# A change to a kernel

A Trainium2 kernel in Tile for eight cores. Each change is traced through the code before it is run; then its result is given, and at the end why.

## The inputs

From the reference program:

~~~python
kernel_name = 'mk_flamingo_gated_d2_seqx_r8_33f818'
~~~

The reference program's inputs, by name, type and shape, before any split over the cores:

~~~text
x: bfloat16 [64, 64, 128]
ctx_1024: bfloat16 [64, 64, 128]
g_xattn: bfloat16 [2]
g_ffn: bfloat16 [2]
L0_xattn_Wg: bfloat16 [128, 8]
L0_xattn_bg: bfloat16 [8]
L0_xattn_W1: bfloat16 [8, 128, 512]
L0_xattn_b1: bfloat16 [8, 512]
L0_xattn_W2: bfloat16 [8, 512, 128]
L0_xattn_b2: bfloat16 [8, 128]
L0_ffn_gate_w: bfloat16 [32, 128]
L0_ffn_gate_bias: bfloat16 [32]
L0_ffn_w_gate: bfloat16 [32, 64, 128]
L0_ffn_w_up: bfloat16 [32, 64, 128]
L0_ffn_w_down: bfloat16 [32, 128, 64]
L0_ffn_sh_gate: bfloat16 [128, 128]
L0_ffn_sh_up: bfloat16 [128, 128]
L0_ffn_sh_down: bfloat16 [128, 128]
L1_xattn_W_Q: bfloat16 [128, 128]
L1_xattn_b_Q: bfloat16 [128]
L1_xattn_W_K: bfloat16 [128, 128]
L1_xattn_b_K: bfloat16 [128]
L1_xattn_W_V: bfloat16 [128, 128]
L1_xattn_b_V: bfloat16 [128]
L1_xattn_W_O: bfloat16 [128, 128]
L1_xattn_b_O: bfloat16 [128]
L1_ffn_W1: bfloat16 [512, 128]
L1_ffn_b1: bfloat16 [512]
L1_ffn_W2: bfloat16 [128, 512]
L1_ffn_b2: bfloat16 [128]
~~~

## The kernel

This version passes the check below. Parts that the changes do not touch are left out, as marked.

~~~python
import contextlib
import concourse.bass as bass
import concourse.tile as tile
from concourse import mybir
from concourse.kernels.custom_comms.mesh import tile_mesh_allgather_device
BF = mybir.dt.bfloat16
HF = mybir.dt.float16
F32 = mybir.dt.float32
ALU = mybir.AluOpType
ACT = mybir.ActivationFunctionType
AX = mybir.AxisListType
GROUPS = [list(range(8))]
BIG = 3.0e38
NH = 2
TH = 2
HT = 256
LEAD = 6000.0
TICK, PHASE = 3413.0, 1850.0
PLA, PLB = "CCCCCCCC", "CCCCCCCC"
LEADG = 3000.0
LEAD3 = 0.0
LEAD4 = 0.0
NM = 4
NB = 4
class Bank:
    def __init__(self, vid, shadow, steps=()):
        self.vid, self.shadow, self.steps = vid, shadow, steps
    def _step(self, method, *args, **kw):
        return Bank(self.vid, getattr(self.shadow, method)(*args, **kw), self.steps + ((method, args, kw),))
    def __getitem__(self, key):
        return self._step("__getitem__", key)
    def __getattr__(self, name):
        if name in ("rearrange", "bitcast", "unsqueeze", "broadcast_to"):
            return lambda *args, **kw: self._step(name, *args, **kw)
        return getattr(self.shadow, name)
    def real(self, bank):
        for method, args, kw in self.steps:
            bank = getattr(bank, method)(*args, **kw)
        return bank
class Engine:
    def __init__(self, sched, name, eng):
        self.sched, self.name = sched, name
    def __getattr__(self, method):
        def call(*args, **kw):
            self.sched.add([(self.name, method)], args, kw)
        return call
class Schedule:
    LAT = {"PE": 200, "DVE": 130, "ACT": 140, "POOL": 90, "SP": 60}
    SELF = {"PE": 0, "DVE": 127, "ACT": 110, "POOL": 101, "SP": 0}
    TABLE = {"Silu": "silu", "Exp": "exp", "Gelu": "gelu"}
    def __init__(self, engines):
        self.engines = engines
        self.ops, self.hist, self.nv, self.kind, self.lead, self.parts = [], {}, 0, {}, 0.0, None
    def bank(self, shadow, kind):
        self.nv += 1
        self.kind[self.nv] = kind
        return Bank(self.nv, shadow)
# ... lines 58 to 61 left out
        row = 1
# ... lines 63 to 103 left out
    @contextlib.contextmanager
    def fuse(self):
        self.parts = []
        yield
        parts, self.parts = self.parts, None
        self.record(parts)
    def add(self, alts, args, kw):
        alts = [(x[0], x[1], x[2] if len(x) > 2 else kw) for x in alts]
        if self.parts is not None:
            self.parts.append((alts, args))
        else:
            self.record([(alts, args)])
    def record(self, parts):
# ... lines 117 to 119 left out
        for alts, args in parts:
# ... lines 121 to 148 left out
            else:
                for e, m, k in alts:
                    x = op["alts"].setdefault(e, [0, []])
                    x[0] = max(x[0], self.cost(e, m, k, w + r))
                    x[1].append((m, args, k))
            if eng == "PE":
                op["weight"] += kw["out"].free_size() * kw["lhsT" if "lhsT" in kw else "in_"].partition_size() / 128
            acc = method == "matmul" and not kw["start"]
            for ap, wr in [(a, False) for a in r] + [(a, True) for a in w]:
                b = self.box(ap)
                if method == "matmul" and wr and kw["start"]:
                    b = (b[0] // 32 * 32, -(-b[1] // 32) * 32, 0, 1 << 20)
                vid = getattr(ap, "vid", None)
                if vid:
                    op["vids"].add(vid)
                me.append((vid or ap.tensor.name, b, wr, acc and wr))
        pe = op["eng"] == "PE"
        for name, b, wr, ac in me:
            for j, b2, wr2, ac2 in self.hist.get(name, []):
                bank = name in self.kind and (self.ops[j]["eng"] == "PE") != pe
                if (wr or wr2) and not (ac and ac2) and b[0] < b2[1] and b2[0] < b[1] and (bank or (b[2] < b2[3] and b2[2] < b[3])):
                    op["pred"][j] = True
        for name, b, wr, ac in me:
            self.hist.setdefault(name, []).append((i, b, wr, ac))
        self.ops.append(op)
    def lat(self, a, ea, eb):
        if a["dma"]:
            return 900
        return self.SELF[ea] if ea == eb else self.LAT[ea]
    def run(self, banks, pools):
# ... lines 179 to 181 left out
        for op in ops:
            for j in op["pred"]:
                succ[j].append(op["i"])
            for v in op["vids"]:
                uses[v] = uses.get(v, 0) + 1
# ... lines 187 to 197 left out
        for op in ops:
            if not left[op["i"]]:
                for e in op["alts"]:
                    avail[e].append(op["i"])
        dma_free = hw_free = 0.0
        table = None
        order = []
        held, idle, place = {}, {b: 0.0 for b in range(len(banks))}, {}
        count = {}
        lane, nd = [0.0] * 8, 0
        def claim(i):
            need = [v for v in ops[i]["vids"] if v not in place]
            if not need:
                return 0.0, []
            allowed, keep = pools[self.kind[need[0]]]
            can = sorted((idle[b], b) for b in allowed if b in idle)
            if len(can) < len(need) + keep:
                return None
            return can[len(need) - 1][0], list(zip(need, [b for _, b in can]))
        while len(order) < len(ops):
            best = None
            for e, lst in avail.items():
                cand, short = [], []
                for i in lst:
                    cl = claim(i)
                    if cl is None:
                        short.append(i)
                        continue
                    t = max(free[e], ready[i], cl[0])
                    if ops[i]["table"] and ops[i]["table"] != table:
                        t += 1283
                    alts = ops[i]["alts"]
                    if len(alts) > 1:
                        mine = t + alts[e][0]
                        if any(max(free[x] + sum(ops[j]["alts"][x][0] for j in avail[x] if prio[j] > prio[i] and ready[j] <= t and (x == "DVE" or len(ops[j]["alts"]) == 1)),
                                   ready[i]) + alts[x][0] < mine for x in alts if x != e):
                            continue
                    cand.append((t, i, cl[1]))
                if short:
                    top = max(short, key=lambda i: prio[i])
# ... lines 238 to 245 left out
            op = ops[i]
            if op["table"]:
                table = op["table"]
            for x in op["alts"]:
                avail[x].remove(i)
# ... lines 251 to 258 left out
            free[e] = end = t + dur
            if op["dma"] and e == "POOL":
                free[e] = t + 510
                end = max(dma_free, t + 1500) + op["dma"] + 3000
# ... lines 263 to 274 left out
            for v in op["vids"]:
                uses[v] -= 1
                held[v] = max(held.get(v, 0.0), end + self.LAT[e])
                if not uses[v]:
                    idle[place[v]] = held[v]
            order.append(i)
            for k in succ[i]:
                left[k] -= 1
                if not left[k]:
                    for x in ops[k]["alts"]:
                        avail[x].append(k)
                    ready[k] = max((ops[j]["end"] + 0 for j in ops[k]["pred"] if "end" in ops[j]), default=0.0)
                ready[k] = max(ready[k], end + self.lat(op, e, ops[k]["eng"]))
            op["end"] = end
        real = lambda a: a.real(banks[place[a.vid]][:]) if isinstance(a, Bank) else a
# ... lines 290 to 294 left out
def input_shard_spec():
    ax = ("core_a", "core_b", "hbm")
    return {"x": (ax, None, None), "ctx_1024": (ax, None, None)}
def kernel(tc, ins, outs):
# ... lines 299 to 301 left out
    with contextlib.ExitStack() as st:
        cst = st.enter_context(tc.sbuf_pool(name="cst", bufs=1))
        pp = st.enter_context(tc.psum_pool(name="pp", bufs=1))
        banks = [pp.tile([128, 512], F32, name="ps%d" % i, tag="ps%d" % i) for i in range(8)]
        turn = {}
        sch = Schedule({"DVE": nc.vector, "ACT": nc.scalar, "POOL": nc.gpsimd, "PE": nc.tensor, "SP": nc.sync})
        V, S, G, PE, SP = [Engine(sch, n, e) for n, e in sch.engines.items()]
        def bank(kind, dt=F32):
            b = sch.bank(banks[0][:], kind)
            return b if dt == F32 else b.bitcast(dt)
        big = bigt = lambda dt=F32: bank("big", dt)
        sm = lambda dt=F32: bank("sm", dt)
        ya = lambda: bank("ya")
        def yacc():
            return ya()[:, 0:HT].rearrange("p (t d) -> p t d", d=128)
        def c(shape, dt, name):
            return cst.tile(shape, dt, name=name, tag=name)
        works = {}
        def w(shape, dt, name, bufs=2):
            k = turn.get(name, 0)
            turn[name] = k + 1
            key = "%s_%d" % (name, k % bufs)
            if key not in works:
                works[key] = c(shape, dt, key)
            return works[key]
        man = contextlib.ExitStack()
        man.enter_context(tc.manual_schedule(engines=None))
# ... lines 329 to 335 left out
        brow = c([1, 4, 128], BF, "brow")
        SP.dma_start(out=brow[0:1, 0, 0:8], in_=ins["L0_xattn_bg"].unsqueeze(0))
        w1 = c([128, 8, 512], BF, "w1")
        w1p = c([128, 8, 512], HF, "w1p")
        for g in range(4):
            SP.dma_start(out=w1[:, 2 * g:2 * g + 2, :], in_=ins["L0_xattn_W1"][2 * g:2 * g + 2].rearrange("e d f -> d e f"))
        G.dma_start(out=w1p[127:128, :, :], in_=ins["L0_xattn_b1"].unsqueeze(0))
        kx = c([128, NH * NB, 2, 2, 64], HF, "kx")
        vb = c([128, 64, 2, 9], HF, "vb")
        selc = c([128, 2, 2], F32, "selc")
        msc = c([128, 4], F32, "msc")
# ... lines 347 to 349 left out
        bqe = c([1, 2, 4, 2, 16], BF, "bqe")
        nmx = [c([128, 2, 4, 32], HF, "nmx%d" % h) for h in range(NH)]
        onesl = c([1, 512], BF, "onesl")
        onesrow = c([1, 128], BF, "onesrow")
        def make_identity_(t):
            V.memset(t[:], 0.0)
            G.affine_select(out=t[:], in_=t[:], compare_op=ALU.not_equal, fill=1.0, base=0, pattern=[[-1, 128]], channel_multiplier=1)
        dummy = c([128, 2], F32, "dummy")
        V.memset(dummy[:], 0.0)
        warm = c([128, 512], HF, "warm")
        V.memset(warm[:].bitcast(F32), 0.0)
        V.memset(onesrow[:], 1.0)
        V.memset(onesl[:], 1.0)
        V.memset(bke[:], 0.0)
        V.memset(bqe[:], 0.0)
        S.activation(out=dummy[:, 1:2], in_=dummy[:, 0:1], func=ACT.Silu)
        ident = c([128, 128], BF, "ident")
        make_identity_(ident)
        tm = c([128, 128], BF, "tm")
        G.affine_select(out=tm[:], in_=ident[:], compare_op=ALU.not_equal, fill=-1.0, base=-127, pattern=[[0, 128]], channel_multiplier=1)
        identh = c([128, 128], HF, "identh")
        make_identity_(identh)
        mhalf = c([128, TH], F32, "mhalf")
        V.memset(mhalf[:], -0.5)
# ... lines 374 to 397 left out
        for wT, n in ((wgT, "w_gate"), (wuT, "w_up")):
            flip(wT[:, 0:2048].unsqueeze(1), ins["L0_ffn_" + n].rearrange("e i d -> (e i) d"))
        for wT, m in ((wgT, "sh_gate"), (wuT, "sh_up")):
            flip(wT[:, 2048:2176].unsqueeze(1), ins["L0_ffn_" + m])
        flip(wdT[:, 16:17, :], ins["L0_ffn_sh_down"])
        f1r = c([128, 512], BF, "f1r")
        flip(f1r[:].unsqueeze(1), ins["L1_ffn_W1"])
        f2r = c([128, 512], BF, "f2r")
        flip(f2r[:].rearrange("p (c e) -> p c e", c=4), ins["L1_ffn_W2"])
        def wd_prep():
            for k in range(4):
                G.tensor_copy(out=wdc[:, 4 * k:4 * k + 4, :], in_=wdn[:].rearrange("p (q c) -> p c q", c=16)[:, 4 * k:4 * k + 4, :])
            flip(wdT[:, 0:16, :], wdc[:].rearrange("p c q -> p (c q)"))
        wd_prep()
        def small_loads():
            G.dma_start(out=g_s[:, 0:2], in_=ins["g_xattn"].partition_broadcast(128))
            G.dma_start(out=gw_s[0:32, :], in_=ins["L0_ffn_gate_w"])
            G.dma_start(out=g_s[:, 2:4], in_=ins["g_ffn"].partition_broadcast(128))
            G.dma_start(out=gb_s[:], in_=ins["L0_ffn_gate_bias"].partition_broadcast(128))
            G.dma_start(out=gw_s[32:36, :], in_=ins["L1_ffn_b1"].rearrange("(c p) -> c p", p=128))
            for be, n in ((bke, "b_K"), (bqe, "b_Q")):
                for e in range(2):
                    G.dma_start(out=be[0:1, e, :, 0, :], in_=ins["L1_xattn_" + n].rearrange("(g e c) -> e g c", g=4, e=2)[e].unsqueeze(0))
            for i, n in ((3, "xattn_b_V"), (1, "xattn_b_O"), (2, "ffn_b2")):
                G.dma_start(out=brow[0:1, i, :], in_=ins["L1_" + n].unsqueeze(0))
        small_loads()
        ev_dve = lambda o, i: V.tensor_copy(out=o, in_=i)
        ev_act = lambda o, i: S.copy(out=o, in_=i)
        ev_any = lambda o, i: sch.add([("DVE", "tensor_copy"), ("ACT", "copy")], (), dict(out=o, in_=i))
        ev_q = lambda o, i, b: sch.add([("DVE", "tensor_scalar", dict(out=o, in0=i, scalar1=b, scalar2=None, op0=ALU.add)),
                                        ("ACT", "activation", dict(out=o, in_=i, func=ACT.Identity, bias=b))], (), None)
        ev_k = lambda o, i, m, b: sch.add([("ACT", "activation", dict(out=o, in_=i, func=ACT.Identity, scale=m, bias=b)),
                                           ("DVE", "tensor_scalar", dict(out=o, in0=i, scalar1=m, scalar2=b, op0=ALU.mult, op1=ALU.add))], (), None)
        mult = lambda **kw: sch.add([("DVE", "tensor_tensor"), ("POOL", "tensor_tensor")], (), dict(op=ALU.mult, **kw))
        NT = NH * TH
        wps = ya()
        def keep_warm(n):
            for _ in range(n):
                PE.matmul(out=wps[:], lhsT=warm[:, 0:128], rhs=warm[:], start=True, stop=True)
# ... lines 437 to 440 left out
        lnk = [0]
        def ln_stats(src, pieces=False):
            stt = stp[lnk[0] % 4]
            lnk[0] += 1
            mv = w([128, TH, 2], F32, "bnmv", 3)
            rs = w([128, TH], F32, "bnrs", 3)
            for t in range(TH):
                V.bn_stats(out=stt[:, t, 0:6], in_=src[:, t, :])
            for t in range(TH):
                V.bn_aggr(out=mv[:, t, :], in_=stt[:, t, :])
            G.tensor_tensor(out=rs[:], in0=mv[:, :, 1], in1=mhalf[:], op=ALU.pow)
            return mv, rs
        def ln_norm(src, st_, one=False):
            mv, rs = st_
            xh = w([128, TH, 128], HF, "xh")
            for t in range(TH):
                V.tensor_scalar(out=xh[:, t, :], in0=src[:, t, :], scalar1=mv[:, t, 0:1], scalar2=rs[:, t:t + 1],
                                                                                    op0=ALU.subtract, op1=ALU.mult)
            if one:
                V.memset(xh[:, :, 127:128], 1.0)
            return xh
        def tpose(srcs, get=None):
            dt = srcs[0].dtype
            idt = ident if dt == BF else identh
            p = (get or sm)(dt)
            pv = p[:].rearrange("p (n m) -> p n m", m=128)
            k, m = srcs[0].shape
            for i, s_ in enumerate(srcs):
                PE.transpose(out=pv[0:m, i, 0:k], in_=s_, identity=idt[0:k, 0:k])
            return pv[0:m, 0:len(srcs), 0:k]
        def ln_T(xh, get=None):
            return tpose([xh[:, t, :] for t in range(TH)], get)
        def ln_ev(ps, nm, ev):
            xT = w([128, TH, 128], HF, "xT" + nm)
            ev(xT[:], ps)
            return xT[:].rearrange("p t m -> p (t m)")
# ... lines 477 to 480 left out
        for t in range(NT):
            PE.matmul(out=lgv[:, t, :], lhsT=ctxT[:, 0, HT * (t // TH) + t % TH:HT * (t // TH + 1):2], rhs=wg_s[:], start=True, stop=False)
            PE.matmul(out=lgv[:, t, :], lhsT=onesrow[:], rhs=brow[0:1, 0, 0:8], start=False, stop=True)
        xh1 = [None, None]
        xh1[0] = ln_norm(x_s[:, 0, :, :], st1[0], True)
        def fold(e):
            p = big()
            PE.matmul(out=p[:], lhsT=tm[:], rhs=w1[:, e, :], start=True, stop=True)
            ev_any(w1p[0:127, e, :], p[0:127, :])
        lg = c([128, NT, 8], F32, "lg")
        V.tensor_copy(out=lg[:], in_=lgv)
# ... lines 492 to 494 left out
        V.tensor_copy(out=m8b[:, :, 0:2], in_=m8[:, :, 0:2])
        sm2 = c([128, NT], F32, "sm2")
        V.tensor_tensor(out=sm2[:], in0=m8[:, :, 0], in1=m8[:, :, 1], op=ALU.add)
        ex = c([128, NT, 8], F32, "ex")
        V.scalar_tensor_tensor(out=ex[:], in0=sm2[:].unsqueeze(2).broadcast_to([128, NT, 8]), scalar=-0.5, in1=lg[:], op0=ALU.mult, op1=ALU.add)
        S.activation(out=ex[:], in_=ex[:], func=ACT.Tanh)
        lgr = c([128, NT, 8], F32, "lgr")
        for t in range(NT):
            V.match_replace(out=lgr[:, t, :], in_to_replace=m8b[:, t, :], in_values=lg[:, t, :], imm_value=-BIG)
        msk = c([128, NT, 8], F32, "msk")
        V.tensor_tensor(out=msk[:], in0=lg[:], in1=lgr[:], op=ALU.not_equal)
        V.scalar_tensor_tensor(out=msk[:], in0=ex[:], scalar=1.0, in1=msk[:], op0=ALU.add, op1=ALU.mult)
        xT1 = [None, None]
        p = ln_T(xh1[0])
        xT1[0] = ln_ev(p, "1", ev_dve)
        c1r = c([128, NT, 8, 16], HF, "c1r")
        V.tensor_scalar(out=c1r[:], in0=msk[:].unsqueeze(3).broadcast_to([128, NT, 8, 16]), scalar1=0.5, scalar2=None, op0=ALU.mult)
        cb1 = c([128, NT, 128], HF, "cb1")
        p = tpose([c1r[:, t, :, :].rearrange("p e r -> p (e r)") for t in range(NT)])
        ev_any(cb1[:], p)
        for e in range(8):
            fold(e)
        xh1[1] = ln_norm(x_s[:, 1, :, :], st1[1], True)
        p = ln_T(xh1[1])
        xT1[1] = ln_ev(p, "1", ev_any)
        keep_warm(1)
        tg = c([128, 4], F32, "tg")
        G.memset(wke[:], 0.0)
        G.memset(wqe[:], 0.0)
        for h in range(NH):
            G.memset(nmx[h][:], 0.0)
        sv_ = selc[:].rearrange("p e h -> p (e h)")
        G.tensor_tensor(out=sv_, in0=ident[:, 16:20], in1=ident[:, 52:56], op=ALU.add)
        G.tensor_tensor(out=sv_, in0=sv_, in1=ident[:, 88:92], op=ALU.add)
        G.tensor_tensor(out=sv_, in0=sv_, in1=ident[:, 124:128], op=ALU.add)
        G.memset(vb[:], 0.0)
        for hh in range(2):
            G.memset(vb[64 * hh:64 * hh + 64, :, hh, 8:9], 1.0)
        w1f = w1p[:].rearrange("p e f -> p (e f)")
        def table(func, after, lead=1e6):
            sch.lead = lead
            S.activation(out=dummy[:, 1:2], in_=after, func=func)
            sch.lead = 0.0
        every = [c([128, 8, TH * 128], BF, "every%d" % h) for h in range(NH)]
        x1 = c([128, NH, TH, 128], F32, "x1")
        def moe1(h, plan):
            yv = yacc()
            cb = cb1[:, h * TH:(h + 1) * TH, :].rearrange("p t m -> p (t m)").unsqueeze(1).broadcast_to([128, 2, HT])
            pend = []
            def second():
                q, hs = pend.pop(0)
                for f in range(2):
                    for t in range(TH):
                        PE.matmul(out=yv[:, t, :], lhsT=hs[:, f, t * 128:(t + 1) * 128], rhs=w2[:, 2 * q + f, :], start=False,
                                  stop=(q == 15 and f == 1), skip_group_check=True)
            fin = []
            def finish():
                a, b = fin.pop(0)
                mult(out=a[:], in0=b[:], in1=cb)
            for q in range(16):
                hp = big()
                hv = hp[:].rearrange("p (f t) -> p f t", f=2)
                for f in range(2):
                    PE.matmul(out=hv[:, f, :], lhsT=w1f[:, 2 * q + f::32], rhs=xT1[h], start=True, stop=True)
                if q == 1:
                    for t in range(TH):
                        PE.matmul(out=yv[:, t, :], lhsT=cb1[:, h * TH + t, :], rhs=b2r[:], start=(t == 0), stop=False, skip_group_check=True)
                hs = w([128, 2, HT], HF, "hs", 16)
                old = len(fin)
                if plan[q] == "D":
                    V.scalar_tensor_tensor(out=hs[:], in0=hv, scalar=0.0, in1=cb, op0=ALU.max, op1=ALU.mult)
                else:
                    hr = w([128, 2, HT], HF, "hr", 12)
                    S.activation(out=hr[:], in_=hv, func=ACT.Relu)
                    if True:
                        fin.append((hs, hr))
                yield
                if old:
                    finish()
                pend.append((q, hs))
                if len(pend) > 4:
                    second()
# ... lines 577 to 583 left out
            for t in range(TH):
                if h == 1 and t == 1:
                    for k in range(NH):
                        G.tensor_copy(out=every[k][:, 0, 0:2], in_=x1[:, 1, 0, 0:2])
                V.scalar_tensor_tensor(out=x1[:, h, t, :], in0=yv[:, t, :], scalar=tg[:, 0:1], in1=x_s[:, h, t, :], op0=ALU.mult, op1=ALU.add)
        x2 = c([128, NH, TH, 128], F32, "x2")
        gwT = c([128, 36], BF, "gwT")
        def prep2():
            ev_act(gwT[:].unsqueeze(1), tpose([gw_s[:]], bigt))
            yield
        gbh = c([128, 32], F32, "gbh")
        V.tensor_scalar(out=gbh[:], in0=gb_s[:], scalar1=0.5, scalar2=None, op0=ALU.add)
        def gate2(h, out):
# ... lines 597 to 610 left out
            for t in range(TH):
                PE.matmul(out=lv[:, t, :], lhsT=xT[:, t * 128:(t + 1) * 128], rhs=gwT[:, 0:32], start=True, stop=True)
            out.append(xT)
            yield
            sc = w([128, TH, 32], F32, "sc")
            S.activation(out=sc[:], in_=lv, func=ACT.Tanh, scale=0.5)
            yield
            sb = w([128, TH, 32], F32, "sb")
            V.scalar_tensor_tensor(out=sb[:], in0=sc[:], scalar=0.5, in1=gbh[:].unsqueeze(1).broadcast_to([128, TH, 32]), op0=ALU.mult, op1=ALU.add)
            V.tensor_scalar(out=sc[:], in0=sc[:], scalar1=0.5, scalar2=0.5, op0=ALU.mult, op1=ALU.add)
            yield
            sv = sb[:].rearrange("p t (g a b) -> p (t g) a b", a=2, b=2)
            NG = TH * 8
# ... lines 624 to 651 left out
            V.tensor_tensor(out=mk[:].rearrange("p t (g a) -> p (t g) a", a=4), in0=sb[:].rearrange("p t (g a) -> p (t g) a", a=4),
                            in1=gr[:].rearrange("p t g -> p (t g)").unsqueeze(2).broadcast_to([128, NG, 4]), op=ALU.mult)
            yield
            e8 = w([128, TH, 8], F32, "e8")
# ... lines 656 to 663 left out
            yield
            V.tensor_tensor(out=er[:], in0=er[:], in1=sc[:], op=ALU.mult)
            yield
            s2 = w([128, TH], F32, "s2")
            V.tensor_reduce(out=s2[:], in_=er[:], axis=AX.X, op=ALU.add)
            yield
            V.tensor_scalar(out=s2[:], in0=s2[:], scalar1=1e-20, scalar2=0.4, op0=ALU.add, op1=ALU.mult)
            yield
            V.reciprocal(out=s2[:], in_=s2[:])
            yield
            c2r = w([128, TH, 32, 4], HF, "c2r")
            V.tensor_tensor(out=c2r[:], in0=er[:].unsqueeze(3).broadcast_to([128, TH, 32, 4]), in1=s2[:].unsqueeze(2).unsqueeze(3).broadcast_to([128, TH, 32, 4]), op=ALU.mult)
            yield
            p = tpose([c2r[:, t, :, :].rearrange("p e r -> p (e r)") for t in range(TH)])
            yield
            yield
            cb2 = w([128, TH, 128], HF, "cb2")
            ev_dve(cb2[:], p)
            out.append(cb2[:].rearrange("p t m -> p (t m)").unsqueeze(1).broadcast_to([128, 2, HT]))
        def moe2(h, xT, cb2, plan, last=None):
            yv = yacc()
# ... lines 685 to 687 left out
            def second():
                oi, c0, n, aw = pend.pop(0)
                for k in range(n):
                    for t in range(TH):
                        PE.matmul(out=yv[:, t, :], lhsT=aw[:, k, t * 128:(t + 1) * 128], rhs=wdT[:, c0 + k, :],
                                  start=(oi == 0 and k == 0 and t == 0), stop=(oi == 8), skip_group_check=True)
            def finish():
                a, b, d = fin.pop(0)
                (V.tensor_tensor(out=a[:], in0=b, in1=d[:], op=ALU.mult) if isinstance(b, Bank) else mult(out=a[:], in0=b, in1=d[:]))
            for oi, (c0, c1_) in enumerate(order):
                n = c1_ - c0
                guv = [bank("m%d" % h)[:].rearrange("p (k t) -> p k t", k=2) for _ in range(2)]
                for i, wT in enumerate((wgT, wuT)):
                    for k in range(n):
                        PE.matmul(out=guv[i][:, k, :], lhsT=(wT[:, c0 + k:2048:16] if c0 < 16 else wT[:, 2048:2176]), rhs=xT, start=True, stop=True)
                sg = w([128, 2, HT], HF, "sg", 11)
                S.activation(out=sg[:, 0:n, :], in_=guv[0][:, 0:n, :], func=ACT.Silu)
                if oi == 8 and last is not None:
                    last(sg)
                aw = w([128, 2, HT], HF, "aw", 11)
                if c0 == 16:
                    yield
                    V.tensor_tensor(out=aw[:, 0:n, :], in0=guv[1][:, 0:n, :], in1=sg[:, 0:n, :], op=ALU.mult)
                    yield
                else:
                    av = w([128, 2, HT], HF, "av", 11)
                    how = plan[oi - 1]
                    if how == "C":
                        uh = w([128, 2, HT], HF, "uh", 11)
                        S.copy(out=uh[:], in_=guv[1])
                    yield
                    if len(fin) > 1:
                        finish()
                        yield
                    mult(out=av[:], in0=(uh if how == "C" else sg)[:], in1=cb2)
                    fin.append((aw, guv[1], av) if how == "M" else (aw, av[:], sg))
                    yield
                pend.append((oi, c0, n, aw))
                if len(pend) > 3:
                    second()
# ... lines 728 to 734 left out
            for t in range(TH):
                V.scalar_tensor_tensor(out=x2[:, h, t, :], in0=yv[:, t, :], scalar=tg[:, 2:3], in1=x1[:, h, t, :], op0=ALU.mult, op1=ALU.add)
        cdup = c([128, 8, 2, 64], BF, "cdup")
        G.tensor_copy(out=cdup[:], in_=ctxT[:].rearrange("p a (b k) -> p b a k", k=64).broadcast_to([128, 8, 2, 64]))
        def prep3a():
            for wt, i in ((wke, 0), (wqe, 2)):
                G.tensor_copy(out=wt[:, :, :, 0, :], in_=wqkvo[:, i, :].rearrange("p (g e c) -> p e g c", g=4, e=2))
            V.tensor_reduce(out=msc[:], in_=ident[:].rearrange("p (g x d) -> p x g d", x=4, d=8), axis=AX.XY, op=ALU.add)
        bcol = c([128, 4], F32, "bcol")
        kb = c([128, 2, 2], F32, "kb")
        bvb = c([128, 128], BF, "bvb")
        obb = c([128, 2, 128], F32, "obb")
        def prep3b():
            bp = big()
            for i, be in enumerate((bke, bqe)):
                for e in range(2):
                    PE.matmul(out=bp[:, 2 * i + e:2 * i + e + 1], lhsT=be[0:1, e].rearrange("p g z c -> p (g z c)"), rhs=onesl[:, 0:1],
                              start=(i + e == 0), stop=True, skip_group_check=True)
            V.tensor_copy(out=bcol[:], in_=bp[:, 0:4])
            for e in range(2):
                V.scalar_tensor_tensor(out=kb[:, e, :], in0=msc[:, 0:2], scalar=bcol[:, e:e + 1], in1=selc[:, e, :], op0=ALU.mult, op1=ALU.add)
            bp = big()
            PE.matmul(out=bp[:, 0:128], lhsT=brow[0:1, 3, :], rhs=onesrow[:], start=True, stop=True)
            ev_any(bvb[:], bp[:, 0:128])
            bp = big()
            PE.matmul(out=bp[:, 0:128], lhsT=bvb[:], rhs=wqkvo[:, 3, :], start=True, stop=False, skip_group_check=True)
            PE.matmul(out=bp[:, 0:128], lhsT=onesrow[:], rhs=brow[0:1, 1, :], start=False, stop=True, skip_group_check=True)
            PE.matmul(out=bp[:, 128:256], lhsT=onesrow[:], rhs=brow[0:1, 2, :], start=False, stop=True, skip_group_check=True)
            for i in range(2):
                S.activation(out=obb[:, i, :], in_=bp[:, 128 * i:128 * i + 128], func=ACT.Copy, scale=tg[:, 2 * i + 1:2 * i + 2])
        def prep3():
            prep3a()
            prep3b()
            yield
            for e in range(2):
                kp = big()
                PE.matmul(out=kp[:], lhsT=wke[:, e].rearrange("p g z c -> p (g z c)"), rhs=ctxT[:, 0, :], start=True, stop=True)
                yield
                yield
                for i in range(2):
                    ev_k(kx[:, :, e, i, :], kp[:].rearrange("p (b k) -> p b k", k=64), msc[:, i:i + 1], kb[:, e, i:i + 1])
                    yield
                    yield
            for b4 in range(2):
                vp = big()
                for b in range(4):
                    bb = b4 * 4 + b
                    PE.matmul(out=vp[:, b * 128:(b + 1) * 128], lhsT=cdup[:, bb].rearrange("p a k -> p (a k)"), rhs=wqkvo[:, 1, :],
                              start=(b == 0), stop=(b == 3), skip_group_check=True)
                vv = vp[:].rearrange("p (bj h d) -> p bj h d", bj=32, h=2)
                yield
                for hh in range(2):
                    S.copy(out=vb[64 * hh:64 * hh + 64, b4 * 32:(b4 + 1) * 32, hh, 0:8], in_=vv[64 * hh:64 * hh + 64, :, hh, :])
                yield
        x3 = c([128, NH, TH, 128], F32, "x3")
        x2b = c([128, NH, TH, 128], F32, "x2b")
        x3b = c([128, NH, TH, 128], F32, "x3b")
        def attn_q(h, out):
            xv = x2[:, h, :, :]
            G.tensor_tensor(out=x2b[:, h], in0=xv, in1=obb[:, 0:1].broadcast_to([128, TH, 128]), op=ALU.add)
            qps = ya()
            qpv = qps[:].rearrange("p (e m) -> p e m", e=2)
            st_ = ln_stats(xv)
            yield
            yield
            xh = ln_norm(xv, st_)
            yield
            p = ln_T(xh)
            yield
            xT = ln_ev(p, "3", ev_dve)
            yield
            xb = xT.rearrange("p (t b j) -> p b t j", t=TH, b=NB)
            for e in range(2):
                PE.matmul(out=qpv[:, e, :], lhsT=wqe[:, e].rearrange("p g z c -> p (g z c)"), rhs=xb, start=(e == 0), stop=False, skip_group_check=True)
            yield
            q0 = w([128, 2, NB, 64], HF, "q0")
            for e in range(2):
                ev_q(q0[:, e].rearrange("p b q -> p (b q)"), qpv[:, e], bcol[:, 2 + e:3 + e])
            yield
            nm = w([128, 2, 4, 4], HF, "nm")
            for g0 in (0, 2):
                sps = [big() for g in range(2)]
                for e in range(2):
                    for a in range(2):
                        with sch.fuse():
                            for b in (2 * a, 2 * a + 1):
                                for g in (g0, g0 + 1):
                                    PE.matmul(out=sps[g - g0][64 * (b % 2):64 * (b % 2) + 64, (2 * a + e) * 128:(2 * a + e + 1) * 128],
                                              lhsT=q0[32 * g:32 * g + 32, e, b, :], rhs=kx[32 * g:32 * g + 32, h * NB + b, e].rearrange("p i k -> p (i k)"),
                                              start=True, stop=True, skip_group_check=True, tile_position=(32 * g, 64 * (b % 2)))
                yield
                for g in (g0, g0 + 1):
                    V.tensor_reduce(out=nm[:, :, g, :], in_=sps[g - g0][:].rearrange("p (a x k) -> p a x k", a=2, k=64), axis=AX.X, op=ALU.max, negate=True)
                    yield
            for g in ():
                V.tensor_reduce(out=nm[:, :, g, :], in_=sps[g][:].rearrange("p (a x k) -> p a x k", a=2, k=64), axis=AX.X, op=ALU.max, negate=True)
                yield
            V.tensor_copy(out=nmx[h][:, :, :, 16:32], in_=nm[:].rearrange("p a g x -> p a (g x)").unsqueeze(2).broadcast_to([128, 2, 4, 16]))
            yield
            for e in range(2):
                for bp in range(2):
                    PE.matmul(out=qpv[:, e, bp * 128:(bp + 1) * 128], lhsT=nmx[h][:, bp].rearrange("p g x -> p (g x)"), rhs=identh[:],
                              start=False, stop=True, skip_group_check=True)
            yield
            qx = w([128, 2, NB, 64], HF, "qx")
            for e in range(2):
                ev_q(qx[:, e].rearrange("p b q -> p (b q)"), qpv[:, e], bcol[:, 2 + e:3 + e])
            out.append(qx)
            yield
        def attn_s(h, qx):
            cT = w([128, TH, NB, 32], HF, "cT")
            cs = big()
            for g0 in (0, 2):
                sps = [big() for g in range(2)]
                for b in range(NB):
                    for e in range(2):
                        with sch.fuse():
                            for g in (g0, g0 + 1):
                                PE.matmul(out=sps[g - g0][:].rearrange("p (a e b q) -> p a e b q", a=2, e=2, b=2)[:, b // 2, e, b % 2, :],
                                          lhsT=kx[32 * g:32 * g + 32, h * NB + b, e].rearrange("p i k -> p (i k)"),
                                          rhs=qx[32 * g:32 * g + 32, e, b, :], start=True, stop=True, skip_group_check=True, tile_position=(32 * g, 0))
                yield
                for g in (g0, g0 + 1):
                    pT = w([128, 2, 2, 2, 64], HF, "pT", 8)
                    S.activation(out=pT[:].rearrange("p a e b q -> p (a e b q)"), in_=sps[g - g0][:], func=ACT.Exp, scale=float(8.0 ** -0.5))
                    if h == 1 and g == 3:
                        table(ACT.Gelu, pT[:, 0, 0, 0, 0:1])
                    for a in range(2):
                        for e in range(2):
                            with sch.fuse():
                                for b in range(2):
                                    k = 2 * g + e
                                    PE.matmul(out=cs[64 * b:64 * b + 64, 144 * a + 18 * k:144 * a + 18 * k + 18], lhsT=pT[:, a, e, b, :],
                                              rhs=vb[:, (h * NB + 2 * a + b) * 8 + k].rearrange("p h d -> p (h d)"), start=(k == 0 and a == 0), stop=True,
                                              skip_group_check=True, tile_position=(0, 64 * b))
                yield
            yield
            cv = cs[:, 0:288].rearrange("p (n d) -> p n d", d=9)
            rc = w([128, 32], F32, "rc", 2)
            cr = w([128, 32, 8], HF, "cr", 2)
            V.reciprocal(out=rc[:], in_=cv[:, :, 8])
            V.tensor_tensor(out=cr[:], in0=cv[:, :, 0:8], in1=rc[:].unsqueeze(2).broadcast_to([128, 32, 8]), op=ALU.mult)
            crv = cr[:].rearrange("p (a n) d -> p a (n d)", a=2)
            p = tpose([crv[:, a] for a in range(2)])
            for a in range(2):
                ev_any(cT[:, :, 2 * a:2 * a + 2, :].rearrange("p t b j -> p b t j"), p[:, a, :].rearrange("p (b t j) -> p b t j", b=2, t=TH))
            yield
            ov = sm()
            o2 = ov[:, 0:HT].rearrange("p (t d) -> p t d", t=TH)
            for t in range(TH):
                PE.matmul(out=o2[:, t, :], lhsT=cT[:, t].rearrange("p b j -> p (b j)"), rhs=wqkvo[:, 3, :], start=(t == 0), stop=True, skip_group_check=True)
            yield
            for t in range(TH):
                V.scalar_tensor_tensor(out=x3[:, h, t, :], in0=o2[:, t, :], scalar=tg[:, 1:2], in1=x2b[:, h, t, :], op0=ALU.mult, op1=ALU.add)
            yield
        f1T = c([128, 512], BF, "f1T")
        f2T = c([128, 512], BF, "f2T")
        def prep4():
            ones_f = c([128, 128], F32, "ones_f")
            G.memset(ones_f[:], 1.0 / 65536.0)
            asum = c([128, 2], F32, "asum")
            for i, src in enumerate((f1r, f2r)):
                ab = w([128, 512], BF, "ab")
                S.activation(out=ab[:], in_=src[:], func=ACT.Abs, accum_out=asum[:, i:i + 1])
                yield
            scp = big()
            PE.matmul(out=scp[:, 0:2], lhsT=ones_f[:], rhs=asum[:], start=True, stop=True)
            yield
            thr = c([128, 4], F32, "thr")
            V.tensor_scalar(out=thr[:, 0:2], in0=scp[:, 0:2], scalar1=1e-8, scalar2=0.5, op0=ALU.max, op1=ALU.mult)
            V.tensor_scalar(out=thr[:, 2:4], in0=scp[:, 0:2], scalar1=1e-8, scalar2=-0.5, op0=ALU.max, op1=ALU.mult)
            yield
            for i, (src, ft) in enumerate(((f1r, f1T), (f2r, f2T))):
                neg = w([128, 512], BF, "neg")
                for o, k, op in ((neg, 2 + i, ALU.is_lt), (ft, i, ALU.is_gt)):
                    G.tensor_scalar(out=o[:], in0=src[:], scalar1=thr[:, k:k + 1], scalar2=None, op0=op)
                G.tensor_tensor(out=ft[:], in0=ft[:], in1=neg[:], op=ALU.subtract)
                yield
        mine = [c([128, TH, 128], BF, "mine%d" % h) for h in range(NH)]
        of = out.rearrange("b s d -> (b s) d").rearrange("(r h p t) d -> h r p t d", r=8, h=NH, t=TH)
        def ffn(h):
            xv = x3[:, h, :, :]
            G.tensor_tensor(out=x3b[:, h], in0=xv, in1=obb[:, 1:2].broadcast_to([128, TH, 128]), op=ALU.add)
            st_ = ln_stats(xv)
            yield
            yield
            xh = ln_norm(xv, st_)
            yield
            p = ln_T(xh)
            yield
            xT = ln_ev(p, "4", ev_dve)
            yield
            gh = w([128, 4, HT], HF, "gh")
            for f in range(4):
                hp = big()
                PE.matmul(out=hp[:, 0:HT], lhsT=f1T[:, f * 128:(f + 1) * 128], rhs=xT, start=True, stop=True)
                S.activation(out=gh[:, f, :], in_=hp[:, 0:HT], func=ACT.Gelu, bias=gwT[:, 32 + f:33 + f])
            ov = yacc()
            for f in range(4):
                for t in range(TH):
                    PE.matmul(out=ov[:, t, :], lhsT=gh[:, f, t * 128:(t + 1) * 128], rhs=f2T[:, f * 128:(f + 1) * 128], start=(f == 0 and t == 0), stop=(f == 3), skip_group_check=True)
            yield
            V.scalar_tensor_tensor(out=mine[h][:], in0=ov, scalar=tg[:, 3:4], in1=x3b[:, h, :, :], op0=ALU.mult, op1=ALU.add)
        def send(h):
            tile_mesh_allgather_device(tc, every[h][:], mine[h][:].rearrange("p t d -> p (t d)"), "R p f -> S p R f", replica_groups=GROUPS)
            for r in range(0, 8, 4):
                (nc.sync if r else nc.scalar).dma_start(out=of[h, r:r + 4].rearrange("r p t d -> p r (t d)"), in_=every[h][:, r:r + 4, :])
        def ahead(g, lead):
            while True:
                sch.lead = lead
                r = next(g, "end")
                sch.lead = 0.0
                if r == "end":
                    return
                yield
        def step(g, n=1):
            for _ in range(n):
                if next(g, "end") == "end":
                    return False
            return True
        def chain(*gs):
            for g in gs:
                yield from g
        def run(*gs):
            for g in gs:
                while step(g):
                    pass
        def weave(main, *sides):
            q = 0
            due = [0.0] * len(sides)
            while step(main):
                for i, (g, q0_, n) in enumerate(sides):
                    if q >= q0_:
                        due[i] += n
                        while due[i] >= 1:
                            step(g)
                            due[i] -= 1
                q += 1
        def late(n, f):
            for _ in range(n):
                yield
            f()
        def early():
            S.activation(out=tg[:], in_=g_s[:], func=ACT.Tanh)
        ax = chain(prep2(), ahead(prep4(), LEAD4), ahead(prep3(), LEAD3))
        weave(ahead(moe1(0, "DAPDAPADPADAPADA"), LEAD), (late(6, early), 0, 1), (ax, 5, 0.5))
        ga, gb = [], []
        g0 = ahead(gate2(0, ga), LEAD + LEADG)
        weave(moe1(1, "DAPDAPADPADAPADA"), (g0, 0, 1), (ax, 0, 0.7))
        run(g0, ax)
        g1 = ahead(gate2(1, gb), LEADG)
        weave(ahead(moe2(0, *ga, plan=PLA), LEAD), (g1, 0, 1.5))
        run(g1)
        qa, qb = [], []
        a0 = ahead(attn_q(0, qa), LEAD)
        weave(moe2(1, *gb, plan=PLB, last=lambda sg: table(ACT.Exp, sg[:, 0, 0:1])), (a0, 0, 0.6))
        run(a0)
        a1 = attn_q(1, qb)
# ... lines 993 to 1000 left out
        short = (0, 1, 2, 3, 4, 5)
        sch.run(banks, {"big": (short, 1), "m0": (short, 1), "m1": (short[:NM], 0), "sm": (short, 0), "ya": ((6, 7), 0)})
        man.close()
        send(0)
        send(1)
~~~

## The check

Each version is built for the chip and then run in the instruction-level simulator with its race detector on. The run must end, and the outputs must be finite and agree with the reference within bounds. A version can fail by a data race, a semaphore race, a deadlock, NaN or inf, wrong values, a read of memory that it has not written, or a refusal by the build. The simulator fills memory that was never written with NaN and refuses most reads of bytes that still belong to an earlier tile. Tile gives a tile its slot at its first write; tiles of one tag take their slots in the order in which the code first writes them, while other ready work may be reordered; a deadlock over slots is found when the kernel is built. The race detector takes semaphore waits and drains, with what follows from them, as order. Queue order serves between TensorE's matmuls and transposes, except in the row-tile case below; on another engine it does not order a compute instruction's write after an earlier compute instruction's read, whatever the distance. It also counts as data races, when nothing orders them, two engines on one PSUM bank and 32-partition quadrant, reads included; two matmuls from different row tiles of one tiling mode into one bank and quadrant; and two Pool instructions in which different Q7 cores both read or both write the same 16 partitions, the cores being counted from each operand's start partition. A wait on an engine's compute instruction covers its earlier compute instructions. Most reads of SBUF or PSUM bytes last written under another tensor's name are refused, padding included.

## Change 1, to the kernel above

~~~diff
--- before.py
+++ after.py
@@ -811,74 +811,70 @@
             for e in range(2):
                 ev_q(q0[:, e].rearrange("p b q -> p (b q)"), qpv[:, e], bcol[:, 2 + e:3 + e])
             yield
-            nm = w([128, 2, 4, 4], HF, "nm")
-            for g0 in (0, 2):
-                sps = [big() for g in range(2)]
-                for e in range(2):
-                    for a in range(2):
+            qx = w([128, 2, NB, 64], HF, "qx")
+            out.append(qx)
+            for a in range(2):
+                nm = w([128, 4, 4], HF, "nm", 4)
+                sps = [big() for k in range(2)]
+                for g2 in range(2):
+                    for e in range(2):
                         with sch.fuse():
                             for b in (2 * a, 2 * a + 1):
-                                for g in (g0, g0 + 1):
-                                    PE.matmul(out=sps[g - g0][64 * (b % 2):64 * (b % 2) + 64, (2 * a + e) * 128:(2 * a + e + 1) * 128],
+                                for k in range(2):
+                                    g = 2 * k + g2
+                                    PE.matmul(out=sps[k][64 * (b % 2):64 * (b % 2) + 64, (2 * g2 + e) * 128:(2 * g2 + e + 1) * 128],
                                               lhsT=q0[32 * g:32 * g + 32, e, b, :], rhs=kx[32 * g:32 * g + 32, h * NB + b, e].rearrange("p i k -> p (i k)"),
                                               start=True, stop=True, skip_group_check=True, tile_position=(32 * g, 64 * (b % 2)))
                 yield
-                for g in (g0, g0 + 1):
-                    V.tensor_reduce(out=nm[:, :, g, :], in_=sps[g - g0][:].rearrange("p (a x k) -> p a x k", a=2, k=64), axis=AX.X, op=ALU.max, negate=True)
+                for k in range(2):
+                    V.tensor_reduce(out=nm[:, 2 * k:2 * k + 2, :], in_=sps[k][:].rearrange("p (a x k) -> p a x k", a=2, k=64), axis=AX.X, op=ALU.max, negate=True)
                     yield
-            for g in ():
-                V.tensor_reduce(out=nm[:, :, g, :], in_=sps[g][:].rearrange("p (a x k) -> p a x k", a=2, k=64), axis=AX.X, op=ALU.max, negate=True)
-                yield
-            V.tensor_copy(out=nmx[h][:, :, :, 16:32], in_=nm[:].rearrange("p a g x -> p a (g x)").unsqueeze(2).broadcast_to([128, 2, 4, 16]))
-            yield
-            for e in range(2):
-                for bp in range(2):
-                    PE.matmul(out=qpv[:, e, bp * 128:(bp + 1) * 128], lhsT=nmx[h][:, bp].rearrange("p g x -> p (g x)"), rhs=identh[:],
+                V.tensor_copy(out=nmx[h][:, a, :, 16:32], in_=nm[:].rearrange("p g x -> p (g x)").unsqueeze(1).broadcast_to([128, 4, 16]))
+                yield
+                for e in range(2):
+                    PE.matmul(out=qpv[:, e, a * 128:(a + 1) * 128], lhsT=nmx[h][:, a].rearrange("p g x -> p (g x)"), rhs=identh[:],
                               start=False, stop=True, skip_group_check=True)
-            yield
-            qx = w([128, 2, NB, 64], HF, "qx")
-            for e in range(2):
-                ev_q(qx[:, e].rearrange("p b q -> p (b q)"), qpv[:, e], bcol[:, 2 + e:3 + e])
-            out.append(qx)
-            yield
+                yield
+                for e in range(2):
+                    ev_q(qx[:, e, 2 * a:2 * a + 2].rearrange("p b q -> p (b q)"), qpv[:, e, a * 128:(a + 1) * 128], bcol[:, 2 + e:3 + e])
+                yield
         def attn_s(h, qx):
             cT = w([128, TH, NB, 32], HF, "cT")
-            cs = big()
-            for g0 in (0, 2):
-                sps = [big() for g in range(2)]
-                for b in range(NB):
-                    for e in range(2):
-                        with sch.fuse():
-                            for g in (g0, g0 + 1):
-                                PE.matmul(out=sps[g - g0][:].rearrange("p (a e b q) -> p a e b q", a=2, e=2, b=2)[:, b // 2, e, b % 2, :],
-                                          lhsT=kx[32 * g:32 * g + 32, h * NB + b, e].rearrange("p i k -> p (i k)"),
-                                          rhs=qx[32 * g:32 * g + 32, e, b, :], start=True, stop=True, skip_group_check=True, tile_position=(32 * g, 0))
-                yield
-                for g in (g0, g0 + 1):
-                    pT = w([128, 2, 2, 2, 64], HF, "pT", 8)
-                    S.activation(out=pT[:].rearrange("p a e b q -> p (a e b q)"), in_=sps[g - g0][:], func=ACT.Exp, scale=float(8.0 ** -0.5))
-                    if h == 1 and g == 3:
-                        table(ACT.Gelu, pT[:, 0, 0, 0, 0:1])
-                    for a in range(2):
+            for a in range(2):
+                sps = [big() for k in range(2)]
+                for g2 in range(2):
+                    for b in range(2):
                         for e in range(2):
                             with sch.fuse():
+                                for k in range(2):
+                                    g = 2 * k + g2
+                                    PE.matmul(out=sps[k][:].rearrange("p (g e b q) -> p g e b q", g=2, e=2, b=2)[:, g2, e, b, :],
+                                              lhsT=kx[32 * g:32 * g + 32, h * NB + 2 * a + b, e].rearrange("p i k -> p (i k)"),
+                                              rhs=qx[32 * g:32 * g + 32, e, 2 * a + b, :], start=True, stop=True, skip_group_check=True, tile_position=(32 * g, 0))
+                yield
+                cs = big()
+                for k in range(2):
+                    pT = w([128, 2, 2, 2, 64], HF, "pT", 8)
+                    S.activation(out=pT[:].rearrange("p g e b q -> p (g e b q)"), in_=sps[k][:], func=ACT.Exp, scale=float(8.0 ** -0.5))
+                    if h == 1 and a == 1 and k == 1:
+                        table(ACT.Gelu, pT[:, 0, 0, 0, 0:1])
+                    for g2 in range(2):
+                        for e in range(2):
+                            n = 4 * k + 2 * g2 + e
+                            with sch.fuse():
                                 for b in range(2):
-                                    k = 2 * g + e
-                                    PE.matmul(out=cs[64 * b:64 * b + 64, 144 * a + 18 * k:144 * a + 18 * k + 18], lhsT=pT[:, a, e, b, :],
-                                              rhs=vb[:, (h * NB + 2 * a + b) * 8 + k].rearrange("p h d -> p (h d)"), start=(k == 0 and a == 0), stop=True,
+                                    PE.matmul(out=cs[64 * b:64 * b + 64, 18 * n:18 * n + 18], lhsT=pT[:, g2, e, b, :],
+                                              rhs=vb[:, (h * NB + 2 * a + b) * 8 + n].rearrange("p h d -> p (h d)"), start=(n == 0), stop=True,
                                               skip_group_check=True, tile_position=(0, 64 * b))
                 yield
-            yield
-            cv = cs[:, 0:288].rearrange("p (n d) -> p n d", d=9)
-            rc = w([128, 32], F32, "rc", 2)
-            cr = w([128, 32, 8], HF, "cr", 2)
-            V.reciprocal(out=rc[:], in_=cv[:, :, 8])
-            V.tensor_tensor(out=cr[:], in0=cv[:, :, 0:8], in1=rc[:].unsqueeze(2).broadcast_to([128, 32, 8]), op=ALU.mult)
-            crv = cr[:].rearrange("p (a n) d -> p a (n d)", a=2)
-            p = tpose([crv[:, a] for a in range(2)])
-            for a in range(2):
-                ev_any(cT[:, :, 2 * a:2 * a + 2, :].rearrange("p t b j -> p b t j"), p[:, a, :].rearrange("p (b t j) -> p b t j", b=2, t=TH))
-            yield
+                cv = cs[:, 0:144].rearrange("p (n d) -> p n d", d=9)
+                rc = w([128, 16], F32, "rc", 4)
+                cr = w([128, 16, 8], HF, "cr", 4)
+                V.reciprocal(out=rc[:], in_=cv[:, :, 8])
+                V.tensor_tensor(out=cr[:], in0=cv[:, :, 0:8], in1=rc[:].unsqueeze(2).broadcast_to([128, 16, 8]), op=ALU.mult)
+                p = tpose([cr[:].rearrange("p n d -> p (n d)")])
+                ev_any(cT[:, :, 2 * a:2 * a + 2, :].rearrange("p t b j -> p b t j"), p[:, 0, :].rearrange("p (b t j) -> p b t j", b=2, t=TH))
+                yield
             ov = sm()
             o2 = ov[:, 0:HT].rearrange("p (t d) -> p t d", t=TH)
             for t in range(TH):
~~~

### Trace

1. The hunk, in order. `attn_q`: `qx` is created and appended before the loop. The loop over `g0` becomes a loop over `a` (a pair of blocks). `nm` shrinks to `[128, 4, 4]` with 4 buffers. `sps[k]` now takes `g = 2 * k + g2`, and the free slot is `(2 * g2 + e) * 128`. The empty loop over `()` goes. The copy into `nmx[h]`, the matmuls with `identh` and the `ev_q` are done per half `a`. `attn_s`: scores are built per `a`, with `g` spread over two banks in the same manner. `cs` becomes one bank per `a` with 144 columns. `rc` and `cr` are halved with 4 buffers. `tpose` takes one source, and the evacuation into `cT` is per half.

2. The column arithmetic of the scores in `attn_q`. For `a`=0, k=0: g2=0 gives g=0 and slots 0 (e=0) and 128 (e=1); g2=1 gives g=1 and slots 256 and 384. Each slot holds 128 columns (i 2, k 64), so 512 fp32 fill one 2 KiB bank. Block b=0 goes to partitions 0-63, b=1 to 64-127. For `a`=1, blocks 2 and 3 use the same halves through `b % 2`. The last trip, k=1, g2=1, e=1, takes g=3, rows 96-127, slot 384 to 512. Everything is in bounds and no two slots overlap.

3. The reduction. `sps[k][:].rearrange("p (a x k) -> p a x k", a=2, k=64)` gives [128, 2, 4, 64], where the first 2 is g2 and x is (e, i). The output `nm[:, 2 * k:2 * k + 2, :]` is [128, 2, 4]. Both k together fill g=0..3, so all 16 values per partition are written before the copy. The copy's input is [128, 4, 16] after the broadcast and its output `nmx[h][:, a, :, 16:32]` is [128, 4, 16]. The other 16 columns come from `G.memset(nmx[h][:], 0.0)`. Coverage is complete.

4. Could the per-half accumulation into `qpv` lose the q sums? `start=False` is used with columns `a * 128:(a + 1) * 128` of each e, and the q matmuls wrote all of them with `start=(e == 0)` first. No later `start=True` targets `qpv`'s bank. The `ev_q` read of half 0 and the matmul of half 1 share that bank on different engines. The scheduler's history marks a bank conflict whenever one side is PE and the partitions overlap, and Tile serializes same-bank pairs of two engines. The sum survives and the read is ordered.

5. Does every element of `qx` have a writer? a=0 writes blocks 0-1, a=1 blocks 2-3, for both e. The early `out.append(qx)` only hands over the handle; the printed `run(a0)` finishes that generator in program order. How `qb` is consumed is in lines left out and is not guessed at. `q0` and `qx` remain separate names.

6. Now the PE order within one `sps` bank. The loops are g2, then e, then a fused group over b and k, with `tile_position=(32 * g, 64 * (b % 2))`. For `a`=0 the writes that reach `sps[0]` are: g2=0, e=0: g=0, row tile 0, column halves 0 and 64; g2=0, e=1: row tile 0 again; g2=1, e=0: g=1, row tile 32, both halves; g2=1, e=1: row tile 32. `sps[1]` sees row tiles 64 and then 96 likewise. In the removed code a bank was `sps[g - g0]`, so it had exactly one g and therefore one row tile.

7. Is anything placed between the row-tile-0 write (g=0, e=1) and the row-tile-32 write (g=1, e=0) that orders them? Both target `sps[0]`, partitions 0-63 for b=0: one bank, quadrants 0 and 1, differing only in columns (128-255 against 256-383). Their inputs `q0` and `kx` were complete beforehand, and the reductions that wait on PE come only after all four groups. In `add`/`record` the history edge between two PE ops needs overlapping columns, because `bank` demands that exactly one side be PE. With `kw["start"]` true, though, the box is widened to columns 0 to 1<<20 over the quadrants, so `pred` does receive an edge.

8. That edge sets the issue order in the schedule only: `SELF["PE"]` is 0 and a same-engine order is queue order. The Trainium skill, on the PSUM page, says that different row tiles cannot access one PSUM bank at the same time, that software must synchronise them, and that two such writes of one tiling mode in one bank and quadrant raise the collision error at four or more fp32 columns per matmul. Tile gives two TensorE instructions queue order only, and that is enough except across row tiles. No semaphore separates this pair. The intermediate matmuls of k=1, on rows 64, belong to another row tile, and being on the same queue they complete no earlier write for the detector.

9. Could the scheduler happen to separate the pair with an unrelated wait? For `attn_q(0)`, MoE matmuls may be picked between fused groups, and a PE wait there would be on another engine's result; a wait on DVE or ACT covers the earlier PE write only if what that engine had waited on covers it, as a later PE instruction would. The reader of `sps[0]` does so only after the whole bank is written. No printed line produces such a chain.

10. `attn_s` repeats the pattern with full column width: `tile_position=(32 * g, 0)`. For `a`=0, `sps[0]` gets row tile 0 for four (b, e) trips, then row tile 32 for four. The trip b=1, e=1 at g=0 and the trip b=0, e=0 at g=1 are adjacent groups in one bank on all four quadrants. The same reader argument applies: `S.activation` reads after all eight. This gives the same unordered pair for both `a` and both `h`.

11. The remaining places. `cs` uses n = 4k + 2·g2 + e = 2g + e, 0..15, columns 18n to 18n+18, up to 288, yet `cv = cs[:, 0:144]`. The range needs resolving: g2 and k give g=0..3 and e=0..1, so n has a maximum of 4+2+1 = 7, and 7·18+18 = 144. The count n is 0..7, 8·18 = 144 columns, 16 groups of 9.

12. The `cs` matmuls contract over all 128 partitions (`tile_position=(0, 64 * b)`), so only column tiles differ, on disjoint quadrants, and `start=(n == 0)` clears each half once. `cr` is [128, 16, 8], 128 columns, and `tpose` gives `p[:, 0, :]` as 128 columns split into b=2, t=2, j=32. The `vb` index uses n, matching 2g+e. These values agree.

13. Weighing. Layout, coverage and accumulation hold. The fault that remains is the placement of two row tiles in each score bank with queue order alone between them, in both `attn_q` and `attn_s`. It does not alter which bytes are addressed, so values in a sequential run would look right; the detector counts it directly. It is met first at the scores of `attn_q(0)`. The forecast is a data race, a PSUM conflict between matmuls of different row tiles.

Verdict before the run: it fails with a data race (chance of passing: 6 in 100).

### Result

The version failed with a data race.

~~~text
concourse.bass_interp.WorkerRaceCondition: Worker process crashed during simulation: 1 (exit code 1), 2 (exit code 1), 3 (exit code 1), 4 (exit code 1), 5 (exit code 1), 6 (exit code 1), 7 (exit code 1), 8 (exit code 1)
Worker 1 raised bass_rust.PsumBankConflict: PSUM bank conflict (core 0): PE WRITE(ps1_101) and the earlier PE WRITE(ps1_101) both use PSUM bank 1, partitions 0-31, and nothing orders them: the earlier instruction is PE instruction #733 and engine PE is only synchronized with PE instructions through #719. PSUM collision: two Tensor Engine matmuls from different row tiles (stationary operands at SBUF partitions 0 and 32, tiling mode 32x64) write the same PSUM bank quadrant (partitions 0-63 and 0-63) without ordering. The PE array runs different row tiles of one tiling mode concurrently; on trn2  [cut]
Prior Instruction I-1059 :  PE Matmult out=[dt.float32@ps1_101_set+128:[[512, 64], [1, 128]]] in=[dt.float16@kx_116_set+128:[[2048, 32], [1, 128]], dt.float16@q0_0_303_set+256:[[512, 32], [1, 64]]] start_tensor_calc=True stop_tensor_calc=True tile_size=(32, 64) tile_position=(0, 0) ldweights=False  layer=timed_kernel
Current Instruction I-1064 :  PE Matmult out=[dt.float32@ps1_101_set+256:[[512, 64], [1, 128]]] in=[dt.float16@kx_116_set+65536:[[2048, 32], [1, 128]], dt.float16@q0_0_303_set+16384:[[512, 32], [1, 64]]] start_tensor_calc=True stop_tensor_calc=True tile_size=(32, 64) tile_position=(32, 0) ldweights=False  layer=timed_kernel
Prior Instruction Traceback:
File "kernel.py", line 998, in kernel
sch.run(banks, {"big": (short, 1), "m0": (short, 1), "m1": (short[:NM], 0), "sm": (short, 0), "ya": ((6, 7), 0)})
File "kernel.py", line 293, in run
getattr(self.engines[e], method)(*map(real, args), **{k: real(v) for k, v in kw.items()})
~~~

## Trying a fix

Steps 6 to 8 found it. The two writes to `ps1_101` (I-1059, columns from 128, `tile_position=(0, 0)`; I-1064, columns from 256, `(32, 0)`) are g=0 and g=1 in `sps[0]`; PE is synchronized through #719, not #733. Step 10 names the twin in `attn_s`. Each bank needs one `g`.

~~~diff
--- before.py
+++ after.py
@@ -816,6 +816,6 @@
             for a in range(2):
                 nm = w([128, 4, 4], HF, "nm", 4)
-                sps = [big() for k in range(2)]
                 for g2 in range(2):
+                    sps = [big() for k in range(2)]
                     for e in range(2):
                         with sch.fuse():
@@ -823,11 +823,11 @@
                                 for k in range(2):
                                     g = 2 * k + g2
-                                    PE.matmul(out=sps[k][64 * (b % 2):64 * (b % 2) + 64, (2 * g2 + e) * 128:(2 * g2 + e + 1) * 128],
+                                    PE.matmul(out=sps[k][64 * (b % 2):64 * (b % 2) + 64, e * 128:(e + 1) * 128],
                                               lhsT=q0[32 * g:32 * g + 32, e, b, :], rhs=kx[32 * g:32 * g + 32, h * NB + b, e].rearrange("p i k -> p (i k)"),
                                               start=True, stop=True, skip_group_check=True, tile_position=(32 * g, 64 * (b % 2)))
-                yield
-                for k in range(2):
-                    V.tensor_reduce(out=nm[:, 2 * k:2 * k + 2, :], in_=sps[k][:].rearrange("p (a x k) -> p a x k", a=2, k=64), axis=AX.X, op=ALU.max, negate=True)
                     yield
+                    for k in range(2):
+                        V.tensor_reduce(out=nm[:, 2 * k + g2, :], in_=sps[k][:, 0:256].rearrange("p (x k) -> p x k", k=64), axis=AX.X, op=ALU.max, negate=True)
+                        yield
                 V.tensor_copy(out=nmx[h][:, a, :, 16:32], in_=nm[:].rearrange("p g x -> p (g x)").unsqueeze(1).broadcast_to([128, 4, 16]))
                 yield
@@ -842,6 +842,7 @@
             cT = w([128, TH, NB, 32], HF, "cT")
             for a in range(2):
-                sps = [big() for k in range(2)]
+                cs = big()
                 for g2 in range(2):
+                    sps = [big() for k in range(2)]
                     for b in range(2):
                         for e in range(2):
@@ -849,20 +850,18 @@
                                 for k in range(2):
                                     g = 2 * k + g2
-                                    PE.matmul(out=sps[k][:].rearrange("p (g e b q) -> p g e b q", g=2, e=2, b=2)[:, g2, e, b, :],
+                                    PE.matmul(out=sps[k][:, 0:256].rearrange("p (e b q) -> p e b q", e=2, b=2)[:, e, b, :],
                                               lhsT=kx[32 * g:32 * g + 32, h * NB + 2 * a + b, e].rearrange("p i k -> p (i k)"),
                                               rhs=qx[32 * g:32 * g + 32, e, 2 * a + b, :], start=True, stop=True, skip_group_check=True, tile_position=(32 * g, 0))
-                yield
-                cs = big()
-                for k in range(2):
-                    pT = w([128, 2, 2, 2, 64], HF, "pT", 8)
-                    S.activation(out=pT[:].rearrange("p g e b q -> p (g e b q)"), in_=sps[k][:], func=ACT.Exp, scale=float(8.0 ** -0.5))
-                    if h == 1 and a == 1 and k == 1:
-                        table(ACT.Gelu, pT[:, 0, 0, 0, 0:1])
-                    for g2 in range(2):
+                    yield
+                    for k in range(2):
+                        pT = w([128, 2, 2, 64], HF, "pT", 8)
+                        S.activation(out=pT[:].rearrange("p e b q -> p (e b q)"), in_=sps[k][:, 0:256], func=ACT.Exp, scale=float(8.0 ** -0.5))
+                        if h == 1 and a == 1 and g2 == 1 and k == 1:
+                            table(ACT.Gelu, pT[:, 0, 0, 0:1])
                         for e in range(2):
                             n = 4 * k + 2 * g2 + e
                             with sch.fuse():
                                 for b in range(2):
-                                    PE.matmul(out=cs[64 * b:64 * b + 64, 18 * n:18 * n + 18], lhsT=pT[:, g2, e, b, :],
+                                    PE.matmul(out=cs[64 * b:64 * b + 64, 18 * n:18 * n + 18], lhsT=pT[:, e, b, :],
                                               rhs=vb[:, (h * NB + 2 * a + b) * 8 + n].rearrange("p h d -> p (h d)"), start=(n == 0), stop=True,
                                               skip_group_check=True, tile_position=(0, 64 * b))
~~~

Each `sps` bank now holds one `g`, 256 columns, and is read before its place can be claimed again, so another row tile's write follows a reader that waited for PE. The start at n=0 is still first in `cs`. The new risk is in the scheduler: a `cs` bank is held while the second pair is claimed, and four such holders would leave two of six banks where three are needed. That is unlikely. The consumer of `qb` is left out. Chance of passing: 80 in 100.

The patched version passed the check.

The run confirms that the scores of `attn_q` and `attn_s` pass with one `g` per bank fill, though neither place was tested alone, and the patched version was not run on a chip. The patch cures the fault and keeps the halves per `a`. It gives up full banks: each fill uses 256 columns, so `attn_q` needs eight reductions per call where the failing version had four, and `attn_s` eight `Exp` activations.

## Why change 1 failed

The deciding rule is in the Trainium skill's PSUM page: matmuls from different row tiles of one tiling mode in one bank and quadrant need synchronisation by software. The message shows that queue order and disjoint columns do not supply it. Before the change, `sps[g - g0]` gave each bank one `g` per fill, with `tensor_reduce` or the `Exp` activation reading it before reuse. A chip would likely be harmed: the page reports error 1004 at four or more fp32 columns per matmul, and these `attn_q` writes have 128.

The trace in hindsight. The forecast was right, and by the reported cause: steps 6 to 8 decided it, and they hold. Step 11 first says "0..15" and "up to 288"; n runs 0..7 and ends at column 7·18+18 = 144, as the same step then corrects. Step 9, on an accidental separating wait, leaned on a schedule whose `run` lines are partly left out; the message settles it for this pair. Step 10's pair in `attn_s` was never reported, because the first conflict stopped the simulation. The patched version lacks it: there too each `sps[k]` holds one row tile per fill.

To carry over. When a change repacks row-tiled matmuls into fewer or fuller PSUM banks, list the row tile of every write to each bank between two synchronised reads. Two row tiles of one tiling mode in the same bank and quadrant need a wait or a drain between them, or an order that follows from one, even with disjoint columns on one queue.
